# Two-layer sequence model: recurrent scan, convolutions, feed-forward and Fourier mode mixing

A Trainium2 kernel in Tile, and a series of changes to it. Each change is traced through the code, then its result is given.

Layer 0 takes each batch through `project`, `scan`, `attend_and_convolve`, `convolve_time`, `open_feed` and `feed_forward`; these are Python generators whose steps `in_turn` interleaves, two stages at a time. Activations are held feature-major as 64 chunks of 128 features, taken in 32 pairs of [128, 2, 512] fp32. TensorE runs matmuls into eight PSUM banks split over five pools, ScalarE and VectorE do activations and elementwise work, and DMA carries intermediates through DRAM tiles. Pools with a few slots per tag bound what is live; Tile adds the waits, while `tc.manual_schedule` keeps TensorE in program order. Layer 1 reads the layer 0 output and transforms it with DFT matrices, mixes modes, and inverts.

## The inputs

The reference program's inputs, by name, type and shape:

~~~text
x: float32 [4, 512, 128, 64]
L0_conv_ln_attn_g: float32 [8192]
L0_conv_ln_attn_b: float32 [8192]
L0_conv_ln_freq_g: float32 [8192]
L0_conv_ln_freq_b: float32 [8192]
L0_conv_ln_time_g: float32 [8192]
L0_conv_ln_time_b: float32 [8192]
L0_conv_Wk: float32 [8192, 64]
L0_conv_Wv: float32 [8192, 64]
L0_conv_Wr: float32 [8192, 64]
L0_conv_Wo: float32 [64, 8192]
L0_conv_w_decay: float32 [64]
L0_conv_freq_W: float32 [64, 64, 3]
L0_conv_freq_b: float32 [64]
L0_conv_time_W: float32 [8192, 1, 3]
L0_conv_time_b: float32 [8192]
L0_conv_time_ln_g: float32 [8192]
L0_conv_time_ln_b: float32 [8192]
L0_conv_ffn_W1: float32 [64, 256]
L0_conv_ffn_b1: float32 [256]
L0_conv_ffn_W2: float32 [256, 64]
L0_conv_ffn_b2: float32 [64]
L1_conv_w_real: float32 [64, 128, 128]
L1_conv_w_imag: float32 [64, 128, 128]
~~~

## The kernel

This version passes the check below. Parts that the changes do not touch are left out, as marked.

~~~python
from contextlib import ExitStack
import numpy as np
import concourse.bass as bass
import concourse.tile as tile
from concourse import mybir
from concourse.masks import make_identity
from concourse._compat import with_exitstack
F32 = mybir.dt.float32
AF = mybir.ActivationFunctionType
ALU = mybir.AluOpType
PSUM = bass.MemoryType.PSUM
DRAM = bass.MemoryType.DRAM
P = 128
T = 512
NF = 128
H = 64
D = NF * H
NCH = D // P
SL = 512
NS = D // SL
NPR = NCH // 2
NT = T // P
S = 64
FF = 4 * H
M = 128
KMA = 25
HALO = KMA // 2
TURN = 16
MODES = np.concatenate([np.arange(0, M, 4), np.arange(2, M, 4), np.arange(1, M, 2)])
IMAG = np.roll(MODES, H)
HALVES = np.arange(D).reshape(-1, 2, 2, 2, H)
HALVES[:, 1] = HALVES[:, 1, :, ::-1].copy()
HALVES = HALVES.reshape(D)
EPS = 1e-5
# ... lines 35 to 60 left out
):
    B = x.shape[0]
    dram = ctx.enter_context(tc.tile_pool(name="dram", bufs=1, space=DRAM))
    x4 = [dram.tile([T, D], F32, tag=f"x4_{b}", name=f"x4_{b}") for b in range(B)]
# ... lines 65 to 67 left out
def layer0(ctx, tc, dram, x, xt, vecs, wkvr, wo, wdec, wconv, fbias, w1, fb1, w2, fb2, x4):
    nc = tc.nc
    B = x.shape[0]
    x2d = [dram.tile([NCH, P, T], F32, tag=f"x2_{b}", name=f"x2_{b}") for b in range(B)]
    tod = [dram.tile([NCH, P, T], F32, tag=f"to_{b}", name=f"to_{b}") for b in range(B)]
    cgd = dram.tile([NCH, 2, P], F32, tag="cgd", name="cgd")
    decay = ctx.enter_context(tc.tile_pool(name="decay", bufs=1))
    fr = ctx.enter_context(tc.tile_pool(name="fr", bufs=3))
    const = ctx.enter_context(tc.tile_pool(name="const", bufs=1))
    bk = ctx.enter_context(tc.tile_pool(name="bk", bufs=2))
    rowp = ctx.enter_context(tc.tile_pool(name="rowp", bufs=1))
    tiny = ctx.enter_context(tc.tile_pool(name="tiny", bufs=2))
    ps_a = ctx.enter_context(tc.tile_pool(name="ps_a", bufs=1, space=PSUM))
    ps_c = ctx.enter_context(tc.tile_pool(name="ps_c", bufs=1, space=PSUM))
    ps_s = ctx.enter_context(tc.tile_pool(name="ps_s", bufs=1, space=PSUM))
    ps_m = ctx.enter_context(tc.tile_pool(name="ps_m", bufs=1, space=PSUM))
    ps_p = ctx.enter_context(tc.tile_pool(name="ps_p", bufs=1, space=PSUM))
    def two(pool, tag):
        return pool.tile([P, 2, SL], F32, tag=tag, name=tag)
    ident = const.tile([P, P], F32, name="ident")
    make_identity(nc, ident)
    mhalf = const.tile([P, NT], F32, name="mhalf")
    nc.gpsimd.memset(mhalf, -0.5)
    ones = const.tile([P, 32], F32, name="ones")
    nc.gpsimd.memset(ones, 1.0)
    pick = const.tile([P, 2], F32, name="pick")
# ... lines 94 to 96 left out
    onesd = const.tile([P, 1], F32, name="onesd")
    nc.gpsimd.memset(onesd, 1.0 / D)
    def load(name, src):
        t = const.tile(list(src.shape), F32, name=name)
        nc.scalar.dma_start(t, src)
        return t
# ... lines 103 to 110 left out
    sel = const.tile([P, 2, 2, S], F32, name="sel")
# ... lines 112 to 115 left out
    nc.scalar.activation(dec, dec, AF.Exp, scale=-1.0)
    decb = decay.tile([P, T], F32, name="decb")
    nc.vector.tensor_copy(decb, dec.to_broadcast([P, T]))
    cgr = const.tile([P, NPR, H], F32, name="cgr")
    at_one = const.tile([P, 2], F32, name="at_one")
    nc.vector.tensor_reduce(at_one[:, 0:1], ident.rearrange("p (q k) -> p q k", k=32)[:, :, 1], mybir.AxisListType.X, ALU.add)
    nc.vector.tensor_scalar(at_one[:, 1:2], at_one[:, 0:1], -1.0, 1.0, ALU.mult, ALU.add)
    tb_all = vec[:, TB, :]
    fix = vec[:, G3 : B3 + 1, :].rearrange("p k c -> p c k")
    AHEAD = 14
    halves = [slice(0, H), slice(H, P)]
    def neighbours(q, c):
        return (c - 1, q), (c + 1, 1 - q)
    def rows_of(q, d):
        return 1 - q if d < 0 else q
    def prepare():
        both = rowp.tile([P, SL], F32, tag="rg", name="both")[:, 0:P].rearrange("p (k c) -> p k c", k=2)
        pcs = two(ps_c, "c"), two(ps_m, "m")
        for k, v in ((0, G2), (1, B2)):
            for r in range(2):
                for q in range(2):
                    j = r if q == 0 else 1 - r
                    o, src = pcs[r][:, k, 0:NCH], vec[:, v, :]
                    at = slice(2 * q + j, NCH, 4)
                    nc.tensor.matmul(
                        o[:, at], lhsT=wc_sb[:, q, 0:P], rhs=src[:, at], start=q == 0, stop=True,
                        skip_group_check=True,
                    )
                for q in range(2):
                    j = r if q == 0 else 1 - r
                    for d, n in neighbours(q, 0):
                        first, last = 2 * q + j, 2 * q + j + NCH - 4
                        first, last = first + 4 * (first + d < 0), last - 4 * (last + d >= NCH)
                        qn = (first + d) // 2 % 2
                        rs = halves[rows_of(qn, d)]
                        nc.tensor.matmul(
                            pcs[r][halves[n], k, first : last + 1 : 4], lhsT=wc_sb[rs, qn, P:],
                            rhs=vec[rs, v, first + d : last + d + 1 : 4], start=False, stop=True,
                            skip_group_check=True,
                        )
        for r in range(2):
            for q in range(2):
                at = slice(2 * q + (r if q == 0 else 1 - r), NCH, 4)
                nc.vector.tensor_scalar_mul(both[:, 0, at], pcs[r][:, 0, at], -1.0)
                nc.vector.tensor_scalar(both[:, 1, at], pcs[r][:, 1, at], fb_sb, None, ALU.add)
        pg = two(ps_c, "c")
        nc.tensor.transpose(pg[:, 0, 0:P], both.rearrange("p k c -> p (k c)"), ident)
        cgt = rowp.tile([P, SL], F32, tag="state", name="cgt")[:, 0:P]
        nc.vector.tensor_copy(cgt, pg[:, 0, 0:P])
        for k in range(2):
            nc.scalar.dma_start(cgd[:, k, :], cgt[k * NCH : (k + 1) * NCH, :])
        cg4 = cgd.rearrange("(i j) k (h m) -> h j k i m", j=2, h=2)
        for h in range(2):
            for j in range(2):
                q = 32 * (2 * h + j)
                nc.scalar.dma_start(cgr[q : q + 2, :, :], cg4[h, j])
        t012 = rowp.tile([P, SL], F32, tag="rg", name="t012")[:, 0 : 3 * NCH].rearrange("p (k c) -> p k c", k=3)
        t0, t1, t2 = t012[:, 0, :], t012[:, 1, :], t012[:, 2, :]
        nc.vector.tensor_tensor(t0, vec[:, W0, :], vec[:, B3, :], ALU.mult)
        nc.vector.tensor_tensor(t1, vec[:, W1, :], vec[:, B3, :], ALU.mult)
        nc.vector.tensor_tensor(t1, t1, t0, ALU.add)
        nc.vector.tensor_tensor(t2, vec[:, W2, :], vec[:, B3, :], ALU.mult)
        nc.vector.tensor_tensor(t2, t2, t1, ALU.add)
        nc.vector.tensor_tensor(tb_all, vec[:, TB, :], t2, ALU.add)
        for k in (W0, W1, W2):
            nc.vector.tensor_tensor(vec[:, k, :], vec[:, k, :], vec[:, G3, :], ALU.mult)
        nc.vector.tensor_scalar_mul(fix[:, :, 0], t1, -1.0)
        nc.vector.tensor_scalar_mul(fix[:, :, 1], t0, -1.0)
    sums = {}
    def rsqrt(rs, var):
        nc.gpsimd.tensor_scalar(rs, var, EPS, None, ALU.add)
        nc.gpsimd.tensor_tensor(rs, rs, mhalf, ALU.pow)
    def cols(name):
        return tiny.tile([P, NT], F32, tag=name, name=name)
    def spread(ps, col):
        for t in range(NT):
            nc.tensor.matmul(
                ps[:, t * P : (t + 1) * P], lhsT=col[:, t : t + 1].to_broadcast([P, P]), rhs=ident,
                start=True, stop=True,
            )
    def add_up(st, i, pair, squares, first, last):
        for j in range(2):
            for k, src in ((0, pair), (1, squares)):
                q = 2 * j + k
                nc.tensor.matmul(
                    st[32 * q : 32 * q + 32, :], lhsT=ones, rhs=src[:, j, :],
                    start=first, stop=last,
                )
    def finish(st, bank, tag):
        s_sb = rowp.tile([P, SL], F32, tag="s", name="s_sb")
        nc.scalar.copy(s_sb, st)
        yield CHAIN
        pm = bank()
        for t in range(NT):
            nc.tensor.matmul(
                pm[:, 2 * t : 2 * t + 2], lhsT=s_sb[:, t * P : (t + 1) * P], rhs=pick,
                start=True, stop=True,
            )
        me = tiny.tile([P, NT, 2], F32, tag=f"me{tag}", name="me")
        nc.vector.tensor_copy(me.rearrange("p t k -> p (t k)"), pm[:, 0 : 2 * NT])
        return me[:, :, 0], me[:, :, 1]
    def moments(mean, square, tag):
        var, rs, mrs = cols(f"var{tag}"), cols(f"rs{tag}"), cols(f"mrs{tag}")
        nc.vector.tensor_tensor(var, mean, mean, ALU.mult)
        nc.vector.tensor_tensor(var, square, var, ALU.subtract)
        rsqrt(rs, var)
        nc.vector.tensor_tensor(mrs, mean, rs, ALU.mult)
        return rs, mrs
    def rows(bank, a, b, names):
        both = rowp.tile([P, 2, SL], F32, tag=names, name=names)
        for k, col in enumerate((a, b)):
            pb = bank()
            spread(pb, col)
            nc.scalar.copy(both[:, k, :], pb)
            yield CHAIN
        return both[:, 0, :], both[:, 1, :]
    def pair_of(row):
        return row.unsqueeze(1).to_broadcast([P, 2, SL])
    def load_x(b, i):
        xp = fr.tile([P, 2, SL], F32, tag="xp", name="xp")
        nc.sync.dma_start(xp, xt[b, 2 * i : 2 * i + 2].rearrange("c p t -> p c t"))
        return xp
    def spare(tag, n):
        return fr.tile([P, 2, n], F32, tag=tag, name=tag, bufs={"z": 4, "wx": 2}.get(tag, 3))
    def c_bank():
        return two(ps_c, "c")
    def of_a():
        return two(ps_a, "a")[:, 0, :]
    def of_p():
        return ps_p.tile([P, SL], F32, tag="p", name="p")
# ... lines 246 to 258 left out
    def project(b):
        pa = two(ps_m, "m") if b == 1 else two(ps_a, "a")
        held[0] = b == 1
        if b == 0:
            psum_w = ps_p.tile([P, SL], F32, tag="p", name="psum_w")
        stt = rowp.tile([P, NT, NS, 6], F32, tag="stt", name="stt")
        def token_major(i, xk):
            s, h = i // 2, i % 2 * 2
            nc.sync.dma_start(
                xk, x[b, h * P : (h + 2) * P, s * SL : (s + 1) * SL].rearrange("(t p) d -> p t d", p=P)
            )
            return xk
        def statistics(i, xk):
            s, h = i // 2, i % 2 * 2
            for t in range(2):
                stats = nc.vector.bn_stats(stt[:, h + t, s, :], xk[:, t, :])
                if b > 1:
                    tc.keep_in_program_order(stats)
        def weights(i):
            if i < NPR:
                w = spare("wx", 4 * S + SL).rearrange("p k n -> p (k n)")[:, 0 : 16 * S]
                w = w.rearrange("p (c s) -> p c s", c=4)
                nc.sync.dma_start(w, wkvr[2 * i : 2 * i + 4, :, 0 : 4 * S].rearrange("c p s -> p c s"))
                for k in range(2):
                    ws[i + k] = w[:, 2 * k : 2 * k + 2, :]
        def scale_weights(i, wq, pinned=False):
            for j in range(2):
                w = wq[:, j, 0 : 3 * S]
                scaled = nc.vector.tensor_scalar_mul(w, w, vec[:, G1, 2 * i + j : 2 * i + j + 1])
                if pinned:
                    tc.keep_in_program_order(scaled)
        ws, xps, xks = {}, {}, {}
        if b > 1:
            weights(0)
            scale_weights(0, ws[0])
            xps[0] = load_x(b, 0)
        for i in range(NPR):
            first, last = i == 0, i == NPR - 1
            if b > 1:
                xks[i] = token_major(i, two(bk, "sq" if i % 2 else "x2"))
                if i % 2 == 0:
                    weights(i + 2)
                if not last:
                    xps[i + 1] = load_x(b, i + 1)
                wq, xp = ws.pop(i), xps.pop(i)
                for k in (i - 2, NPR - 2, NPR - 1) if last else (i - 2,):
                    if k in xks:
                        statistics(k, xks.pop(k))
            else:
                if unscanned[0]:
                    wq, xk = two(fr, "x1")[:, :, 0 : 4 * S + 3], spare("z", SL)
                else:
                    both = spare("wx", 4 * S + SL)
                    wq, xk = both[:, :, 0 : 4 * S], both[:, :, 4 * S :]
                n = 4 * S + 2 * (b == 0)
                nc.sync.dma_start(wq[:, :, 0 : n], wkvr[2 * i : 2 * i + 2, :, 0 : n].rearrange("c p s -> p c s"))
                xp = load_x(b, i)
                statistics(i, token_major(i, xk))
            if b == 0:
                nc.gpsimd.memset(wq[:, :, n:], 1.0)
                for j in range(2):
                    c = 2 * i + j
                    w = wq[:, j, :]
                    nc.tensor.matmul(
                        psum_w[0 : S + 2, 0 : 4 * S + 3], lhsT=w[:, 3 * S : 4 * S + 2], rhs=w,
                        start=c == 0, stop=c == NCH - 1,
                    )
            if b < 2:
                scale_weights(i, wq)
            elif not last:
                scale_weights(i + 1, ws[i + 1], True)
            for j in range(2):
                for k in range(2):
                    nc.tensor.matmul(
                        pa[:, k, :], lhsT=wq[:, j, k * P : (k + 1) * P], rhs=xp[:, j, :],
                        start=first and j == 0, stop=last and j == 1,
                    )
                yield 1.0
        kvrg = rowp.tile([P, 2, SL], F32, tag="kvrg", name="kvrg")
        nc.scalar.copy(kvrg, pa)
        held[0] = False
        projected[b] = (kvrg, stt, psum_w) if b == 0 else (kvrg, stt)
    def scan(b):
        kvrg, stt, *left = projected.pop(b)
        bank = of_p if b == 1 else of_a
        rs, sq = cols("rs1"), cols("sq1")
        mean = cols("mean1")
        var = cols("var1")
        mv = tiny.tile([P, NT, 2], F32, tag="mv", name="mv")
        for t in range(NT):
            nc.vector.bn_aggr(mv[:, t, :], stt[:, t, :, :])
        nc.vector.tensor_copy(mean, mv[:, :, 0])
        nc.vector.tensor_tensor(sq, mean, mean, ALU.mult)
        nc.vector.tensor_tensor(sq, sq, mv[:, :, 1], ALU.add)
        nc.vector.tensor_copy(var, mv[:, :, 1])
        rsqrt(rs, var)
        if b == 0:
            psum_w, = left
            w_sb = rowp.tile([P, SL], F32, tag="rg", name="w_sb")
            nc.vector.tensor_copy(w_sb[0 : S + 2, 0 : 4 * S + 3], psum_w[0 : S + 2, 0 : 4 * S + 3])
            twice = rowp.tile([P, SL], F32, tag="state", name="twice")
            t4 = twice[S : S + 2, 0 : 6 * S].rearrange("p (q i s) -> p q i s", i=2, s=S)
# ... lines 361 to 373 left out
            gw = sums["gw"] = const.tile([P, 3], F32, name="gw")
            bw = sums["bw"] = const.tile([P, 3], F32, name="bw")
# ... lines 376 to 378 left out
            qo = sums["qo"] = const.tile([P, S + 1], F32, name="qo")
# ... lines 380 to 401 left out
        rg = rowp.tile([P, SL], F32, tag="rg", name="rg")
# ... lines 403 to 407 left out
        state = rowp.tile([P, SL], F32, tag="state", name="state")
        nc.vector.tensor_tensor_scan(state, decb, kv[:, 0, :], 0.0, ALU.mult, ALU.add)
        rst = rowp.tile([P, SL], F32, tag="rst", name="rst", bufs=2)
        nc.vector.tensor_tensor(rst, rg, state, ALU.mult)
        yield CHAIN
        pq = bank()
        nc.tensor.matmul(pq[S:P, :], lhsT=qo[S:P, 0:S], rhs=rst[S:P, :], start=True, stop=True)
        hs = rowp.tile([P, SL], F32, tag="rg", name="hs")
        nc.vector.scalar_tensor_tensor(hs[S:P, :], kvrg[S:P, 1, :], 2.0, pq[S:P, :], ALU.mult, ALU.add)
        nc.vector.tensor_tensor(hs[S:P, :], hs[S:P, :], rst[S:P, :], ALU.mult)
        yield CHAIN
        pe = bank()
        for t in range(NT):
            tt = slice(t * P, (t + 1) * P)
            nc.tensor.matmul(pe[:, t : t + 1], lhsT=rst[S:P, tt], rhs=qo[S:P, S:], start=True, stop=True)
            nc.tensor.matmul(pe[:, NT + t : NT + t + 1], lhsT=hs[S:P, tt], rhs=onesd[S:P, :], start=True, stop=True)
        mean2 = cols("mean2")
        nc.vector.tensor_tensor(mean2, pe[:, 0:NT], mean, ALU.add)
        nc.vector.tensor_tensor(sq, pe[:, NT : 2 * NT], sq, ALU.add)
        rs, mrs = moments(mean2, sq, 2)
        scanned[b] = rst, rs, mrs
        unscanned[0] = False
        yield CHAIN
    def attend_and_convolve(b):
        rst, rs, mrs = scanned.pop(b)
        rb, mb = yield from rows(of_a, rs, mrs, "rm4" if b == 1 else "rm")
        nc.vector.tensor_scalar(mb, mb, at_one[:, 1:2], at_one[:, 0:1], ALU.mult, ALU.add)
        x1s, zs, ws, waiting = {}, {}, {}, {}
        by_dma = b == 1
        late = 3 if by_dma else 2
        def attend(i):
            added = by_dma and i % 2 == 1
            if not added:
                xp = load_x(b, i)
            wo_sb = fr.tile([P, P], F32, tag="wo", name="wo_sb")
            nc.sync.dma_start(wo_sb, wo[:, i, :])
            at = two(ps_a, "a")
            for j in range(2):
                js = slice(j * S, (j + 1) * S)
                nc.tensor.matmul(at[:, j, :], lhsT=wo_sb[js, :], rhs=rst[js, :], start=True, stop=True)
            x1 = spare("wx", 4 * S + SL)[:, :, 0:SL] if added else spare("x1", SL)
            x1s[i] = x1
            if added:
                nc.scalar.copy(x1, at)
                nc.gpsimd.dma_start(x1, xt[b, 2 * i : 2 * i + 2].rearrange("c p t -> p c t"), accum_op=ALU.add)
            else:
                nc.vector.tensor_tensor(x1, at, xp, ALU.add)
                normalize(i)
            if i and by_dma and not added:
                normalize(i - 1, True)
        def normalize(i, pinned=False):
            z = fr.tile([P, 2, SL], F32, tag="z", name="z", bufs=4)
            for j in range(2):
                zs[2 * i + j] = z[:, j, :]
            product = nc.vector.tensor_tensor(z, x1s[i], pair_of(rb), ALU.mult)
            if pinned:
                tc.keep_in_program_order(product)
        def scaled(i):
            wcs = fr.tile([P, 2, P + H], F32, tag="wcs", name="wcs")
            for j in range(2):
                c = 2 * i + j
                ws[c] = wcs[:, j, :]
                nc.scalar.mul(wcs[:, j, :], wc_sb[:, i % 2, :], vec[:, G2, c : c + 1])
        def convolve(i):
            cv = c_bank() if i % 2 or held[0] else two(ps_m, "m")
            for h in range(2):
                for j in range(2):
                    q = 32 * (2 * h + j)
                    nc.tensor.matmul(
                        cv[h * H : (h + 1) * H, j, :], lhsT=cgr[q : q + 2, i, :], rhs=mb[q : q + 2, :],
                        start=True, stop=False,
                    )
            for j in range(2):
                c = 2 * i + j
                for n, h in neighbours(i % 2, c):
                    if 0 <= n < NCH:
                        rs = halves[rows_of(n // 2 % 2, n - c)]
                        nc.tensor.matmul(
                            cv[halves[h], j, :], lhsT=ws[n][rs, P:], rhs=zs[n][rs, :], start=False, stop=False
                        )
            for j in range(2):
                c = 2 * i + j
                nc.tensor.matmul(cv[:, j, :], lhsT=ws[c][:, 0:P], rhs=zs[c], start=False, stop=True)
            nc.scalar.activation(cv, cv, AF.Gelu_apprx_tanh)
            x2 = two(bk, "x2")
            nc.vector.tensor_tensor(x2, cv, x1s.pop(i), ALU.add)
            nc.gpsimd.dma_start(x2d[b][2 * i : 2 * i + 2].rearrange("c p t -> p c t"), x2)
            sq2 = bk.tile([P, 2, SL], F32, tag="sq", name="sq2")
            nc.scalar.activation(sq2, x2, AF.Square)
            for c in (2 * i - 2, 2 * i - 1):
                zs.pop(c, None)
                ws.pop(c, None)
            if i + 2 < NPR:
                scaled(i + 2)
            waiting[i] = x2, sq2
        for i in range(NPR + late + 1):
            while begin[attend_and_convolve] < b + (min(i, 3) - 3) / 4:
                yield BLOCKED
            if i < 2:
                scaled(i)
            if i < NPR:
                attend(i)
                yield 1.0
            elif i == NPR and by_dma:
                normalize(NPR - 1, True)
            if late <= i < NPR + late:
                convolve(i - late)
                yield 5.0
            while i == 3 and feeding[0]:
                yield BLOCKED
            if i == 3:
                st = ps_s.tile([P, SL], F32, tag="s", name="st")
                free_s[0] = False
            if i > late:
                add_up(st, i - late - 1, *waiting.pop(i - late - 1), i == late + 1, i == NPR + late)
                yield 1.0
            if b == 0 and i >= NPR and i < NPR + 2:
                begin[attend_and_convolve] = b + (0.25 if i == NPR else 0.75)
        begin[attend_and_convolve], free_s[0] = b + 1, True
        mean3, sq3 = yield from finish(st, of_a, 3)
        carried[b] = moments(mean3, sq3, 3)
    def fetch(tag, src, b, i):
        t = bk.tile([P, 2, SL], F32, tag=tag, name=tag, bufs=3 if tag == "kx" else 2)
        nc.sync.dma_start(t, src[b][2 * i : 2 * i + 2].rearrange("c p t -> p c t"))
        return t
    def normed(b, i, x2, xr, rb, mb, pinned=False):
        nc.sync.dma_start(x2, x2d[b][2 * i : 2 * i + 2].rearrange("c p t -> p c t"))
        first = nc.vector.tensor_tensor(xr, x2, pair_of(rb), ALU.mult)
        if pinned:
            tc.keep_in_program_order(first)
        nc.vector.tensor_tensor(xr, xr, pair_of(mb), ALU.subtract)
    def tapped(b, i, xr, to, pinned=False):
        for j in range(2):
            c = slice(2 * i + j, 2 * i + j + 1)
            nc.scalar.activation(
                to[:, j, :], xr[:, j, :], AF.Identity, bias=tb_all[:, c], scale=vec[:, W2, c]
            )
            for k, w in ((1, W1), (2, W0)):
                tap = nc.vector.scalar_tensor_tensor(
                    to[:, j, k:], xr[:, j, : SL - k], vec[:, w, c], to[:, j, k:], ALU.mult, ALU.add
                )
                if pinned and j == 0 and k == 1:
                    tc.keep_in_program_order(tap)
        cc = slice(2 * i, 2 * i + 2)
        nc.gpsimd.tensor_tensor(to[:, :, 0:2], to[:, :, 0:2], fix[:, cc, :], ALU.add)
        nc.gpsimd.dma_start(tod[b][cc].rearrange("c p t -> p c t"), to)
    def convolve_ahead(b, bank):
        rb, mb = yield from rows(bank, *carried[b], "rm3")
        ahead[b] = rb, mb
        for i in range(AHEAD):
            xr = spare("x1", SL)
            normed(b, i, xr, xr, rb, mb, True)
            yield
            tapped(b, i, xr, spare("z", SL), True)
            yield
    def convolve_time(b):
        bank = of_a if b == B - 1 else of_p
        made = AHEAD if b in ahead else 0
        moment = carried.pop(b)
        if made:
            rb, mb = ahead.pop(b)
        else:
            rb, mb = yield from rows(bank, *moment, "rm" if b == B - 1 else "rm3")
        st = bank()
        waiting, added = [], 0
        n = NPR - made
        for k in range(n + 2):
            while waiting and waiting[0][0] == k - 2:
                add_up(st, 0, *waiting.pop(0)[1:], added == 0, added == NPR - 1)
                added += 1
            if k < n:
                if b == B - 1:
                    x2, xr, to, sq = spare("xp", SL), spare("x1", SL), spare("z", SL), two(bk, "sq")
                else:
                    x2 = bk.tile([P, 2, SL], F32, tag="kx", name="x2", bufs=3)
                    xr, to = two(bk, "kd"), bk.tile([P, 2, SL], F32, tag="k3", name="to", bufs=3)
                    sq = bk.tile([P, 2, SL], F32, tag="sq4", name="sq4", bufs=2)
                normed(b, made + k, x2, xr, rb, mb, made > 0 and k < 4)
                tapped(b, made + k, xr, to)
                nc.scalar.activation(sq, to, AF.Square)
                waiting.append((k, to, sq))
                i = k * made // n
                if i != (k + 1) * made // n:
                    to = fetch("kh", tod, b, i)
                    sq = bk.tile([P, 2, SL], F32, tag="mid", name="sq5", bufs=4)
                    nc.scalar.activation(sq, to, AF.Square)
                    waiting.append((k, to, sq))
            yield 7.0 * (NPR + 2) / (n + 2)
        mean, sq = yield from finish(st, bank, 4)
        causal[b] = moments(mean, sq, 4)
    def residual(b, i):
        rb, mb = scale[b]
        x2 = fetch("kx", x2d, b, i)
        to = fetch("kh", tod, b, i)
        d = two(bk, "kd")
        nc.vector.tensor_tensor(d, to, pair_of(rb), ALU.mult)
        nc.vector.tensor_tensor(d, d, pair_of(mb), ALU.subtract)
        return x2, d
    def add_residual(b, i, x2, d):
        x3 = spare("z", SL) if b == B - 1 and i < 2 else bk.tile([P, 2, SL], F32, tag="k3", name="x3", bufs=3)
        for j in range(2):
            c = slice(2 * i + j, 2 * i + j + 1)
            tc.keep_in_program_order(nc.scalar.activation(
                d[:, j, :], d[:, j, :], AF.Identity, bias=vec[:, B4, c], scale=vec[:, G4, c]
            ))
        nc.vector.tensor_tensor(x3, d, x2, ALU.add)
        return x3
    def open_feed(b):
        last = b == B - 1
        scale[b] = yield from rows(of_a if last else of_p, *causal.pop(b), "rm3" if last else "rm4")
        opened[b] = {}
        for i in range(2):
            opened[b][i] = add_residual(b, i, *residual(b, i))
            yield CHAIN
    def feed_forward(b):
# ... lines 623 to 629 left out
        def unit():
            turn[0] ^= 1
            return two(ps_m, "m") if turn[0] else c_bank()
        def widen(i, q):
            x3 = x3s[i]
            pm = unit()
            for h in range(2):
                for j in range(2):
                    nc.tensor.matmul(
                        pm[halves[j], h, :], lhsT=w1_sb[halves[h], q * H : (q + 1) * H], rhs=x3[halves[h], j, :],
                        start=True, stop=True,
                    )
            mid = mids[i, q] = bk.tile([P, 2, SL], F32, tag="mid", name="mid", bufs=4)
            nc.scalar.activation(mid, pm, AF.Gelu_apprx_tanh, bias=fb1_sb[:, q : q + 1])
        def narrow(i, q):
            if q == 0:
                sums2[i] = of_p(), ps_s.tile([P, SL], F32, tag="s", name="pb")
# ... lines 647 to 659 left out
            else:
                x4s[i] = [bk.tile([P, SL], F32, tag="x4t", name="x4t", bufs=3) for _ in range(2)]
            for j, pa in enumerate(sums2.pop(i)):
                nc.vector.scalar_tensor_tensor(x4s[i][j], pa, fb2_sb, x3[:, j, :], ALU.add, ALU.add)
        def store(i):
# ... lines 665 to 669 left out
            if i % 2 == 0:
                obs[s] = bk.tile([P, NT, SL], F32, tag="ob", name="ob")
# ... lines 672 to 686 left out
        for i in range(NPR + lag):
            if i >= lag:
                store(i - lag)
            for q in range(4):
                done += quarter
                if i < NPR:
# ... lines 693 to 698 left out
                    if i + 2 < NPR and q == 3:
                        x3s[i + 2] = add_residual(b, i + 2, *coming)
                    narrow(i, q)
                if q == 3 and b + 2 < B and i > 1:
                    early = early or convolve_ahead(b + 1, lambda: unit()[:, 0, :])
                    next(early, None)
                if q == 3 or narrowly:
                    yield done
                    done = 0.0
        feeding[0] = False
    CHAIN = 6.0
    BLOCKED = -1.0
    def run(b, stages):
        for stage, share in stages:
            for weight in stage(b):
                if weight == CHAIN or stage is attend_and_convolve:
                    narrowly.add((stage, b))
                elif weight != BLOCKED:
                    narrowly.discard((stage, b))
                yield BLOCKED if weight == BLOCKED else weight * share / whole[stage]
            narrowly.discard((stage, b))
    def in_turn(leads, *pairs):
        at, running = [0.0, 0.0], [None, None]
        def step(k):
            n = int(at[k])
            b, *stages = pairs[n][k]
            if running[k] is None:
                first = stages[0][0]
                if first in needed and b not in needed[first]:
                    return False
                running[k] = run(b, stages)
            share = next(running[k], None)
            if share == BLOCKED:
                return False
            if share is None:
                running[k] = None
                at[k] = n + 1.0
            else:
                at[k] = min(at[k] + share, n + 0.999)
            return True
        while min(at) < len(pairs):
            n = int(at[0])
            lead = leads[n] + (leads[n + 1] - leads[n]) * (at[0] - n) if n < len(pairs) else 0.0
            k = 1 if at[1] < at[0] + lead else 0
            if at[k] >= len(pairs) or not step(k):
                step(1 - k)
    def nothing(b):
        yield 1.0
    J, Z, A, C, O, F = project, scan, attend_and_convolve, convolve_time, open_feed, feed_forward
    begin[A] = 0
    needed = {A: scanned, C: carried, O: causal, F: opened}
    whole = {
        J: 2.0 * NPR, Z: 7 * CHAIN, A: 7.0 * NPR + 3 * CHAIN, C: 7.0 * (NPR + 2) + 3 * CHAIN, O: 4 * CHAIN,
        F: 9.0 * (NPR + 1), nothing: 1.0,
    }
    with tc.manual_schedule(engines={nc.tensor.engine}):
        for _ in project(0):
            pass
        prepare()
# ... lines 758 to 769 left out
def layer1(ctx, tc, x4, wri, dftv, dftd, dfte, idfte, idfto, avg, avgh, out):
    nc = tc.nc
    B = len(x4)
    CG = 4
    G = 2
    dft = ctx.enter_context(tc.tile_pool(name="dft", bufs=1))
    io = ctx.enter_context(tc.tile_pool(name="io", bufs=2))
    const = ctx.enter_context(tc.tile_pool(name="const1", bufs=1))
    spec = ctx.enter_context(tc.tile_pool(name="spec", bufs=1))
    ps = ctx.enter_context(tc.tile_pool(name="ps", bufs=4, space=PSUM))
    def load(pool, eng, name, src):
        t = pool.tile(list(src.shape), F32, name=name)
        eng.dma_start(t, src)
        return t
# ... lines 784 to 790 left out
    def bank(tag):
        return ps.tile([P, SL], F32, tag=tag, name=tag)
    def by_c(row):
        return row.rearrange("p (a c l) -> p a l c", c=H, l=2)
    def by_n(row):
        return row.rearrange("p (a l c) -> p a l c", c=H, l=2)
    def evacuate(i, dst, src):
        if i % 2:
            nc.scalar.copy(dst, src)
        else:
            nc.vector.tensor_copy(dst, src)
    def slab(b, s):
        xin = io.tile([P, NT, SL], F32, tag="big", name="xin", bufs=5)
        nc.sync.dma_start(
            xin, x4[b][:, s * SL : (s + 1) * SL].rearrange("(c p) d -> p c d", p=P)
        )
        return xin
    def shifted_slab(b, s):
        xin = io.tile([P, NT, SL], F32, tag="big", name="xin", bufs=5)
        c = slice(s * SL, (s + 1) * SL)
        nc.sync.dma_start(xin[TURN:P, 0, :], x4[b][0 : P - TURN, c])
        nc.sync.dma_start(xin[0:TURN, 0, :], x4[b][T - TURN : T, c])
        nc.sync.dma_start(xin[:, 1:NT, :], x4[b][P - TURN : T - TURN, c].rearrange("(c p) d -> p c d", p=P))
        return xin
    def transform(b, xf):
        for g in range(NS // 2):
            edge = io.tile([P, SL], F32, tag="edge", name="edge")
            uv, ev, pf = [], [], []
            for k in range(2):
# ... lines 820 to 827 left out
                u = io.tile([P, 2, SL], F32, tag="uv0", name="u")
                v = io.tile([P, 2, SL], F32, tag="uv1", name="v")
                nc.vector.tensor_tensor(v, xin[:, 0:2, :], xin[:, 2:4, :], ALU.subtract)
                nc.vector.tensor_tensor(u, xin[:, 0:2, :], xin[:, 2:4, :], ALU.add)
                t = io.tile([P, 2, SL], F32, tag="ev", name="ev")
# ... lines 833 to 866 left out
    def mix(xf):
        xc = xf.rearrange("p b r (a c l) -> p b r a c l", c=H, l=2)
        for g in range(H // CG):
            w = io.tile([P, CG, 2, 2, M], F32, tag="big", name="w", bufs=5)
# ... lines 871 to 895 left out
    def invert(b, xf):
        halves = {}
        def waves(s):
# ... lines 899 to 905 left out
            even = io.tile([P, 2, SL], F32, tag="ev", name="even")
            two = io.tile([P, SL], F32, tag="even", name="two")
# ... lines 908 to 911 left out
            for i in range(2):
                pm = io.tile([P, 2, SL], F32, tag=f"uv{i}", name="pm")
# ... lines 914 to 916 left out
        def trends(s):
            c = slice(s * SL, (s + 1) * SL)
            xin = slab(b, s)
            halo = io.tile([P, SL], F32, tag="edge", name="halo")
# ... lines 921 to 942 left out
    with tc.manual_schedule(engines={nc.tensor.engine}):
        for b0 in range(0, B, G):
            xf = spec.tile([P, G, 2, D], F32, tag="xf", name="xf")
# ... lines 946 to 991 left out
    def cols(v):
        return v[HALVES].reshape(NCH, P).T
# ... lines 994 to 1030 left out
def kernel(**inputs):
# ... lines 1032 to 1037 left out
    args = [nc.dram_tensor(f"in_{n}", v.shape, F32, kind="ExternalInput").ap() for n, v in arrays.items()]
    args.append(nc.dram_tensor("out_0", (x.shape[0], T, D), F32, kind="ExternalOutput").ap())
# ... lines 1040 to 1044 left out
~~~

## The check

Each version is built for the chip and then run in the instruction-level simulator with its race detector on. The run must end, and the outputs must be finite and agree with the reference within bounds. A version can fail by a data race (a PSUM bank conflict among them), a semaphore race, a deadlock, NaN or inf, wrong values, a read of memory that it has not written, or a refusal by the build. The simulator fills memory that was never written with NaN and refuses most reads of bytes that still belong to an earlier tile. Tile gives a tile its slot at its first write; tiles of one tag take their slots in the order in which the code first writes them, while other ready work may be reordered; a deadlock over slots is found when the kernel is built.

## Change 1, to the kernel above

~~~diff
--- before.py
+++ after.py
@@ -432,36 +432,23 @@
         rst, rs, mrs = scanned.pop(b)
         rb, mb = yield from rows(of_a, rs, mrs, "rm4" if b == 1 else "rm")
         nc.vector.tensor_scalar(mb, mb, at_one[:, 1:2], at_one[:, 0:1], ALU.mult, ALU.add)
-        x1s, zs, ws, waiting = {}, {}, {}, {}
-        by_dma = b == 1
-        late = 3 if by_dma else 2
+        x1s, zs, ws, cvs, waiting = {}, {}, {}, {}, {}
         def attend(i):
-            added = by_dma and i % 2 == 1
-            if not added:
-                xp = load_x(b, i)
+            xp = load_x(b, i)
             wo_sb = fr.tile([P, P], F32, tag="wo", name="wo_sb")
             nc.sync.dma_start(wo_sb, wo[:, i, :])
             at = two(ps_a, "a")
             for j in range(2):
-                js = slice(j * S, (j + 1) * S)
-                nc.tensor.matmul(at[:, j, :], lhsT=wo_sb[js, :], rhs=rst[js, :], start=True, stop=True)
-            x1 = spare("wx", 4 * S + SL)[:, :, 0:SL] if added else spare("x1", SL)
-            x1s[i] = x1
-            if added:
-                nc.scalar.copy(x1, at)
-                nc.gpsimd.dma_start(x1, xt[b, 2 * i : 2 * i + 2].rearrange("c p t -> p c t"), accum_op=ALU.add)
-            else:
-                nc.vector.tensor_tensor(x1, at, xp, ALU.add)
-                normalize(i)
-            if i and by_dma and not added:
-                normalize(i - 1, True)
-        def normalize(i, pinned=False):
+                for hs in halves:
+                    nc.tensor.matmul(
+                        at[hs, j, :], lhsT=wo_sb[halves[j], hs], rhs=rst[halves[j], :], start=True, stop=True
+                    )
+            x1 = x1s[i] = fr.tile([P, 2, SL], F32, tag="x1", name="x1")
+            nc.vector.tensor_tensor(x1, at, xp, ALU.add)
             z = fr.tile([P, 2, SL], F32, tag="z", name="z", bufs=4)
             for j in range(2):
                 zs[2 * i + j] = z[:, j, :]
-            product = nc.vector.tensor_tensor(z, x1s[i], pair_of(rb), ALU.mult)
-            if pinned:
-                tc.keep_in_program_order(product)
+            nc.vector.tensor_tensor(z, x1, pair_of(rb), ALU.mult)
         def scaled(i):
             wcs = fr.tile([P, 2, P + H], F32, tag="wcs", name="wcs")
             for j in range(2):
@@ -500,7 +487,7 @@
             if i + 2 < NPR:
                 scaled(i + 2)
             waiting[i] = x2, sq2
-        for i in range(NPR + late + 1):
+        for i in range(NPR + 3):
             while begin[attend_and_convolve] < b + (min(i, 3) - 3) / 4:
                 yield BLOCKED
             if i < 2:
@@ -508,18 +495,16 @@
             if i < NPR:
                 attend(i)
                 yield 1.0
-            elif i == NPR and by_dma:
-                normalize(NPR - 1, True)
-            if late <= i < NPR + late:
-                convolve(i - late)
+            if 1 < i < NPR + 2:
+                convolve(i - 2)
                 yield 5.0
             while i == 3 and feeding[0]:
                 yield BLOCKED
             if i == 3:
                 st = ps_s.tile([P, SL], F32, tag="s", name="st")
                 free_s[0] = False
-            if i > late:
-                add_up(st, i - late - 1, *waiting.pop(i - late - 1), i == late + 1, i == NPR + late)
+            if i > 2:
+                add_up(st, i - 3, *waiting.pop(i - 3), i == 3, i == NPR + 2)
                 yield 1.0
             if b == 0 and i >= NPR and i < NPR + 2:
                 begin[attend_and_convolve] = b + (0.25 if i == NPR else 0.75)
~~~

The change drops the DMA-accumulate branch of `attend`, so every batch adds `xp` on VectorE with `convolve` two steps behind, and splits each `at` matmul by output half. Two things are to be checked: whether the `x1` and `z` slots cover all tiles live between `attend(i)` and `convolve(i - 2)`, and whether each `start=True` matmul into `at[hs, j, :]` leaves the other half's results intact.

In one trip `attend(i)` writes `x1` and `z` of step i, then `convolve(i - 2)` pops the `x1` of step i - 2 and reads, through `neighbours`, chunks 2(i - 2) - 1 to 2(i - 2) + 2. Those chunks lie in `z` tiles i - 3, i - 2 and i - 1. Three `x1` tiles and four `z` tiles are therefore live, against `bufs=3` in `fr` and `bufs=4` for `z`. The slot that `x1` of step i takes was last read by the add in `convolve(i - 3)`, and the slot that `z` takes by the neighbour matmuls of that same call. Both stand in the trip before, so no request waits on later code.

`at` is [128, 2, 512] fp32, so each j is 2048 bytes, one bank. `hs` is partitions 0-63 or 64-127, two whole quadrants each. The PSUM page of the Trainium skill says that a first matmul clears written-bits, not data, and only in its bank and the quadrants it writes. The row halves `halves[0]` and `halves[1]` also go to different banks. Each half of `at` keeps its product.

Verdict: it passes the check.

Result: the version passed the check.

## Change 2, on top of change 1

~~~diff
--- before.py
+++ after.py
@@ -116,7 +116,9 @@
     nc.scalar.activation(dec, dec, AF.Exp, scale=-1.0)
     decb = decay.tile([P, T], F32, name="decb")
     nc.vector.tensor_copy(decb, dec.to_broadcast([P, T]))
-    cgr = const.tile([P, NPR, H], F32, name="cgr")
+    cgs = [const.tile([P, P], F32, name=f"cg{k}") for k in range(3)]
+    for cg in cgs:
+        nc.gpsimd.memset(cg, 0.0)
     at_one = const.tile([P, 2], F32, name="at_one")
     nc.vector.tensor_reduce(at_one[:, 0:1], ident.rearrange("p (q k) -> p q k", k=32)[:, :, 1], mybir.AxisListType.X, ALU.add)
     nc.vector.tensor_scalar(at_one[:, 1:2], at_one[:, 0:1], -1.0, 1.0, ALU.mult, ALU.add)
@@ -164,11 +166,6 @@
         nc.vector.tensor_copy(cgt, pg[:, 0, 0:P])
         for k in range(2):
             nc.scalar.dma_start(cgd[:, k, :], cgt[k * NCH : (k + 1) * NCH, :])
-        cg4 = cgd.rearrange("(i j) k (h m) -> h j k i m", j=2, h=2)
-        for h in range(2):
-            for j in range(2):
-                q = 32 * (2 * h + j)
-                nc.scalar.dma_start(cgr[q : q + 2, :, :], cg4[h, j])
         t012 = rowp.tile([P, SL], F32, tag="rg", name="t012")[:, 0 : 3 * NCH].rearrange("p (k c) -> p k c", k=3)
         t0, t1, t2 = t012[:, 0, :], t012[:, 1, :], t012[:, 2, :]
         nc.vector.tensor_tensor(t0, vec[:, W0, :], vec[:, B3, :], ALU.mult)
@@ -313,7 +310,7 @@
                 n = 4 * S + 2 * (b == 0)
                 nc.sync.dma_start(wq[:, :, 0 : n], wkvr[2 * i : 2 * i + 2, :, 0 : n].rearrange("c p s -> p c s"))
                 xp = load_x(b, i)
-                statistics(i, token_major(i, xk))
+                token_major(i, xk)
             if b == 0:
                 nc.gpsimd.memset(wq[:, :, n:], 1.0)
                 for j in range(2):
@@ -325,6 +322,7 @@
                     )
             if b < 2:
                 scale_weights(i, wq)
+                statistics(i, xk)
             elif not last:
                 scale_weights(i + 1, ws[i + 1], True)
             for j in range(2):
@@ -450,19 +448,21 @@
                 zs[2 * i + j] = z[:, j, :]
             nc.vector.tensor_tensor(z, x1, pair_of(rb), ALU.mult)
         def scaled(i):
+            for j in range(2):
+                at = H * (j ^ i % 2)
+                nc.sync.dma_start(cgs[i % 3][at : at + 2, :], cgd[2 * i + j])
             wcs = fr.tile([P, 2, P + H], F32, tag="wcs", name="wcs")
             for j in range(2):
                 c = 2 * i + j
                 ws[c] = wcs[:, j, :]
                 nc.scalar.mul(wcs[:, j, :], wc_sb[:, i % 2, :], vec[:, G2, c : c + 1])
-        def convolve(i):
-            cv = c_bank() if i % 2 or held[0] else two(ps_m, "m")
-            for h in range(2):
-                for j in range(2):
-                    q = 32 * (2 * h + j)
+        def around(i):
+            cv = cvs[i] = c_bank() if i % 2 or held[0] else two(ps_m, "m")
+            for j in range(2):
+                rs = halves[j ^ i % 2]
+                for hs in halves:
                     nc.tensor.matmul(
-                        cv[h * H : (h + 1) * H, j, :], lhsT=cgr[q : q + 2, i, :], rhs=mb[q : q + 2, :],
-                        start=True, stop=False,
+                        cv[hs, j, :], lhsT=cgs[i % 3][rs, hs], rhs=mb[rs, :], start=True, stop=False
                     )
             for j in range(2):
                 c = 2 * i + j
@@ -472,14 +472,19 @@
                         nc.tensor.matmul(
                             cv[halves[h], j, :], lhsT=ws[n][rs, P:], rhs=zs[n][rs, :], start=False, stop=False
                         )
+        def convolve(i):
+            cv = cvs.pop(i)
             for j in range(2):
                 c = 2 * i + j
                 nc.tensor.matmul(cv[:, j, :], lhsT=ws[c][:, 0:P], rhs=zs[c], start=False, stop=True)
             nc.scalar.activation(cv, cv, AF.Gelu_apprx_tanh)
-            x2 = two(bk, "x2")
+            if b and i % 3 == 2:
+                both = bk.tile([P, NT, SL], F32, tag="ob", name="both")
+                x2, sq2 = both[:, 0:2, :], both[:, 2:4, :]
+            else:
+                x2, sq2 = two(bk, "x2"), two(bk, "sq")
             nc.vector.tensor_tensor(x2, cv, x1s.pop(i), ALU.add)
             nc.gpsimd.dma_start(x2d[b][2 * i : 2 * i + 2].rearrange("c p t -> p c t"), x2)
-            sq2 = bk.tile([P, 2, SL], F32, tag="sq", name="sq2")
             nc.scalar.activation(sq2, x2, AF.Square)
             for c in (2 * i - 2, 2 * i - 1):
                 zs.pop(c, None)
@@ -487,25 +492,29 @@
             if i + 2 < NPR:
                 scaled(i + 2)
             waiting[i] = x2, sq2
-        for i in range(NPR + 3):
+        late = 4 if b else 3
+        for i in range(NPR + late):
             while begin[attend_and_convolve] < b + (min(i, 3) - 3) / 4:
                 yield BLOCKED
-            if i < 2:
-                scaled(i)
-            if i < NPR:
-                attend(i)
-                yield 1.0
-            if 1 < i < NPR + 2:
-                convolve(i - 2)
-                yield 5.0
             while i == 3 and feeding[0]:
                 yield BLOCKED
             if i == 3:
                 st = ps_s.tile([P, SL], F32, tag="s", name="st")
                 free_s[0] = False
-            if i > 2:
-                add_up(st, i - 3, *waiting.pop(i - 3), i == 3, i == NPR + 2)
-                yield 1.0
+            if i < 2:
+                scaled(i)
+            if i < NPR:
+                attend(i)
+            if 1 < i < NPR + 2:
+                around(i - 2)
+            if b and i > 3:
+                yield 7.0
+            if i >= late:
+                add_up(st, i - late, *waiting.pop(i - late), i == late, i == NPR + late - 1)
+            if 1 < i < NPR + 2:
+                convolve(i - 2)
+            if not b or i <= 3:
+                yield 7.0
             if b == 0 and i >= NPR and i < NPR + 2:
                 begin[attend_and_convolve] = b + (0.25 if i == NPR else 0.75)
         begin[attend_and_convolve], free_s[0] = b + 1, True
~~~

The change replaces `cgr` with three zeroed `cgs` tiles refilled per step, splits `convolve` into `around` and `convolve`, and delays `add_up` for later batches. Two things are to be checked: whether `scaled` refills `cgs[i % 3]` only after its previous `around` reader and before its next, and whether tiles held across `yield 7.0` let every `cv`, `x2`, `sq` and `ob` request get a slot.

For k > 1, `scaled(k)` is called from `convolve(k - 2)`, in trip k. The previous reader of `cgs[k % 3]` is `around(k - 3)`, in trip k - 1, and the next is `around(k)`, in trip k + 2. Batch 1 calls `scaled(0)` only once `begin` is 0.25, after batch 0's `around(30)`, and `scaled(1)` once it is 0.75, after `around(31)`. Every refill rewrites rows 0, 1, 64 and 65, and the other rows stay zero. Writer and reader both use `j ^ i % 2`, which is also the row half of the neighbour matmuls in bank j.

For batch 0 the yield follows `convolve`, so `cv` is not held over a step. Later batches hold `cv` over `yield 7.0` only for i > 3, past the gate on `feeding[0]`. The `cv` two steps earlier was drained by `convolve(i - 4)`. In trip i, `add_up` reads step i - 4 before `convolve(i - 2)` writes. Steps k % 3 of 0 and 1 share two `x2` and two `sq` slots, so each needs the slot of step k - 3, summed in trip k + 1, before trip k + 2 writes it. `ob` needs step k - 6. In batch 0 every step uses `x2` and `sq` and needs the slot of step k - 2, summed in trip k + 1. Every request finds a slot already read out.

Verdict: it passes the check.

Result: the version passed the check.

## Change 3, on top of change 2

~~~diff
--- before.py
+++ after.py
@@ -310,7 +310,7 @@
                 n = 4 * S + 2 * (b == 0)
                 nc.sync.dma_start(wq[:, :, 0 : n], wkvr[2 * i : 2 * i + 2, :, 0 : n].rearrange("c p s -> p c s"))
                 xp = load_x(b, i)
-                token_major(i, xk)
+                statistics(i, token_major(i, xk))
             if b == 0:
                 nc.gpsimd.memset(wq[:, :, n:], 1.0)
                 for j in range(2):
@@ -322,7 +322,6 @@
                     )
             if b < 2:
                 scale_weights(i, wq)
-                statistics(i, xk)
             elif not last:
                 scale_weights(i + 1, ws[i + 1], True)
             for j in range(2):
@@ -459,10 +458,10 @@
         def around(i):
             cv = cvs[i] = c_bank() if i % 2 or held[0] else two(ps_m, "m")
             for j in range(2):
-                rs = halves[j ^ i % 2]
                 for hs in halves:
                     nc.tensor.matmul(
-                        cv[hs, j, :], lhsT=cgs[i % 3][rs, hs], rhs=mb[rs, :], start=True, stop=False
+                        cv[hs, j, :], lhsT=cgs[i % 3][halves[j], hs], rhs=mb[halves[j], :],
+                        start=True, stop=False,
                     )
             for j in range(2):
                 c = 2 * i + j
@@ -478,13 +477,10 @@
                 c = 2 * i + j
                 nc.tensor.matmul(cv[:, j, :], lhsT=ws[c][:, 0:P], rhs=zs[c], start=False, stop=True)
             nc.scalar.activation(cv, cv, AF.Gelu_apprx_tanh)
-            if b and i % 3 == 2:
-                both = bk.tile([P, NT, SL], F32, tag="ob", name="both")
-                x2, sq2 = both[:, 0:2, :], both[:, 2:4, :]
-            else:
-                x2, sq2 = two(bk, "x2"), two(bk, "sq")
+            x2 = two(bk, "x2")
             nc.vector.tensor_tensor(x2, cv, x1s.pop(i), ALU.add)
             nc.gpsimd.dma_start(x2d[b][2 * i : 2 * i + 2].rearrange("c p t -> p c t"), x2)
+            sq2 = bk.tile([P, 2, SL], F32, tag="sq", name="sq2")
             nc.scalar.activation(sq2, x2, AF.Square)
             for c in (2 * i - 2, 2 * i - 1):
                 zs.pop(c, None)
@@ -492,8 +488,7 @@
             if i + 2 < NPR:
                 scaled(i + 2)
             waiting[i] = x2, sq2
-        late = 4 if b else 3
-        for i in range(NPR + late):
+        for i in range(NPR + 3):
             while begin[attend_and_convolve] < b + (min(i, 3) - 3) / 4:
                 yield BLOCKED
             while i == 3 and feeding[0]:
@@ -508,13 +503,12 @@
             if 1 < i < NPR + 2:
                 around(i - 2)
             if b and i > 3:
-                yield 7.0
-            if i >= late:
-                add_up(st, i - late, *waiting.pop(i - late), i == late, i == NPR + late - 1)
+                yield 3.0
+            if i > 2:
+                add_up(st, i - 3, *waiting.pop(i - 3), i == 3, i == NPR + 2)
             if 1 < i < NPR + 2:
                 convolve(i - 2)
-            if not b or i <= 3:
-                yield 7.0
+            yield 4.0 if b and i > 3 else 7.0
             if b == 0 and i >= NPR and i < NPR + 2:
                 begin[attend_and_convolve] = b + (0.25 if i == NPR else 0.75)
         begin[attend_and_convolve], free_s[0] = b + 1, True
~~~

The change moves `statistics` back before `scale_weights`, indexes `cgs` and `mb` by `halves[j]` in `around`, returns `x2` and `sq2` to their own tags, and runs `add_up` one step earlier for later batches. Two things are to be checked: whether the accumulation `around` opens in `cv` survives `yield 3.0` until `convolve`, and whether `cgs[i % 3][halves[j], hs]` holds chunk `2 * i + j` for every `i`.

For batch 0 no yield stands between `around` and `convolve`. Later batches hold `cv` over `yield 3.0` for i > 3, past the gate on `feeding[0]`. The tile owns both banks of the single `c` or `m` slot, and `add_up` writes `st` in `ps_s`, so its bits and sums survive.

`scaled(i)` stores chunk 2i + j at row `H * (j ^ i % 2)`. For odd i, `halves[j]` therefore holds chunk 2i + 1 - j: wrong terms, which only the final comparison would show.

An earlier fault follows from the same line. At i = 1, j = 0, the opening matmul takes `halves[0]`, array rows 0-63, and writes `cv[64:128, 0, :]` of a `c` tile. Then c = 2 has neighbour n = 1 with h = 1; `rows_of(0, -1)` is 1, so rows 64-127 of `ws[1]` and `zs[1]` write that same bank and those partitions. Only the two opening matmuls of j = 1 stand between; they write the other bank, and neither waits for the first write. The PSUM page of the Trainium skill says different row tiles cannot access one bank at once and leaves the ordering to software. The two writes of 512 columns race.

Verdict: it fails with a data race.

Result: the version failed with a data race.

~~~text
PsumBankConflict: PSUM bank conflict (core 0): PE WRITE(c_1138) and the earlier PE WRITE(c_1138) both use PSUM bank 2, partitions 64-95, and nothing orders them: the earlier instruction is PE instruction #330 and engine PE is only synchronized with PE instructions through #320. PSUM collision: two Tensor Engine matmuls from different row tiles (stationary operands at SBUF partitions 0 and 64, tiling mode 64x64) write the same PSUM bank quadrant (partitions 64-127 and 64-127) without ordering. The PE array runs different row tiles of one tiling mode concurrently; on trn2 this is NRT error 1004 (PSUM_COLLISION) at 4 or more fp32 columns per matmul and silently wrong sums at 1-2 columns. Order the two with a semaphore wait, or put them on different banks. (neuron-cc's scheduler fences such pairs, in a pass concourse does not run; Tile serializes the accesses to each PSUM bank.)
[cut]
~~~
